# Placement of the output-projection matmul within the expert phase's TensorE unit loop, with line wrapping and a named constant in the attention phase

A Trainium2 kernel in raw Bass, reviewed for correctness before it was run.

## The reference

~~~python
import numpy as np
import jax
import jax.numpy as jnp
def _softmax(x, axis=-1):
    return jax.nn.softmax(x, axis=axis)
def _gelu(x):
    return jax.nn.gelu(x, approximate=True)
def _silu(x):
    return jax.nn.silu(x)
def _sigmoid(x):
    return jax.nn.sigmoid(x)
def _layernorm(x, axis=-1, eps=1e-05):
    m = jnp.mean(x, axis=axis, keepdims=True)
    v = jnp.var(x, axis=axis, keepdims=True)
    return (x - m) / jnp.sqrt(v + eps)
def _scatter_add(tgt, idx, src, axis=0):
    return tgt.at[idx].add(src)
def _segment_sum(src, seg, n):
    return jax.ops.segment_sum(src, seg, n)
kernel_name = 'mk_prb_d1_jaxref_r8_89347e'
def setup_inputs(seed: int=0):
    np.random.seed(seed)
    _w = jnp.asarray
    def _L0_attn_setup():
        import jax, jax.numpy as jnp
        import numpy as np
        import math
        B, L, H, D, HID = (2, 128, 16, 64, 128)
        def _rope_tables(seq_len, dim):
            inv_freq = 1.0 / 10000.0 ** (jnp.arange(0, dim, 2, dtype=jnp.float32) / dim)
            t = jnp.arange(seq_len, dtype=jnp.float32)
            freqs = jnp.outer(t, inv_freq)
            emb = jnp.concatenate([freqs, freqs], -1)
            return (jnp.cos(emb), jnp.sin(emb))
        def _rotate_half(x):
            x1, x2 = jnp.split(x, 2, axis=-1)
            return jnp.concatenate([-x2, x1], axis=-1)
        def _apply_rope(x, cos, sin):
            return x * cos + _rotate_half(x) * sin
        def _forward(x, w_qkv, w_o, log_p, log_a, w1, b1, w2, b2):
            Bx, Lx, _ = x.shape
            qkv = jnp.dot(x, w_qkv).reshape(Bx, Lx, 3, H, D)
            qkv = jnp.transpose(qkv, (2, 0, 3, 1, 4))
            q, k, v = (qkv[0], qkv[1], qkv[2])
            cos, sin = _rope_tables(Lx, D)
            cos, sin = (cos[None, None], sin[None, None])
            q = _apply_rope(q, cos, sin)
            k = _apply_rope(k, cos, sin)
            scale = 1.0 / math.sqrt(D)
            scores = jnp.einsum('bhid,bhjd->bhij', q, k) * scale
            pos = jnp.arange(Lx, dtype=jnp.float32)
            dist = jnp.abs(pos[None, :] - pos[:, None])
            p = jax.nn.softplus(log_p)
            a = jax.nn.softplus(log_a)
            kerple = -p * jnp.log1p(a * dist[None])
            attn_t = jnp.transpose(scores, (0, 2, 3, 1))
            kerple_t = jnp.broadcast_to(jnp.transpose(kerple, (1, 2, 0))[None], attn_t.shape)
            combined = jnp.concatenate([attn_t, kerple_t], axis=-1)
            hdn = jax.nn.gelu(jnp.dot(combined, w1) + b1, approximate=False)
            refined = jnp.dot(hdn, w2) + b2
            refined = jnp.transpose(refined, (0, 3, 1, 2))
            scores = scores + kerple[None] + refined
            causal = jnp.tril(jnp.ones((Lx, Lx), dtype=bool))
            scores = jnp.where(causal[None, None], scores, -jnp.inf)
            weights = jax.nn.softmax(scores, axis=-1)
            out = jnp.einsum('bhij,bhjd->bhid', weights, v)
            out = jnp.transpose(out, (0, 2, 1, 3)).reshape(Bx, Lx, H * D)
            return jnp.dot(out, w_o)
        key = jax.random.key(seed)
        ks = jax.random.split(key, 8)
        s = 0.02
        return {'x': jax.random.normal(ks[0], (B, L, HID), jnp.float32), 'w_qkv': jax.random.normal(ks[1], (HID, 3 * H * D), jnp.float32) * s, 'w_o': jax.random.normal(ks[2], (H * D, HID), jnp.float32) * s, 'log_p': jax.random.normal(ks[3], (H, 1, 1), jnp.float32) * 0.02, 'log_a': jax.random.normal(ks[4], (H, 1, 1), jnp.float32) * 0.02, 'w1': jax.random.normal(ks[5], (2 * H, 2 * H), jnp.float32) * s, 'b1': jnp.zeros((2 * H,), jnp.float32), 'w2': jax.random.normal(ks[6], (2 * H, H), jnp.float32) * s, 'b2': jnp.zeros((H,), jnp.float32)}
    _L0_attn_in = _L0_attn_setup()
    def _L0_ffn_setup():
        import jax, jax.numpy as jnp
        import numpy as np
        BS, L, D = (4, 256, 128)
        H, E, K = (8, 16, 2)
        HD = D // H
        I = 512 // H
        key = jax.random.key(seed)
        ks = jax.random.split(key, 10)
        s = lambda k, shp, fan: jax.random.normal(k, shp, jnp.float32) / np.sqrt(fan)
        return {'x': jax.random.normal(ks[0], (BS, L, D), jnp.float32), 'Wm': s(ks[1], (D, D), D), 'bm': jnp.zeros((D,), jnp.float32), 'expert_emb': jax.random.normal(ks[2], (HD, E), jnp.float32), 'W1': s(ks[3], (E, HD, I), HD), 'b1': jnp.zeros((E, I), jnp.float32), 'W2': s(ks[4], (E, I, HD), I), 'b2': jnp.zeros((E, HD), jnp.float32), 'Wo': s(ks[5], (D, D), D), 'bo': jnp.zeros((D,), jnp.float32)}
    _L0_ffn_in = _L0_ffn_setup()
    _d = {'L0_attn_x': _L0_attn_in['x'], 'L0_attn_w_qkv': _L0_attn_in['w_qkv'], 'L0_attn_w_o': _L0_attn_in['w_o'], 'L0_attn_log_p': _L0_attn_in['log_p'], 'L0_attn_log_a': _L0_attn_in['log_a'], 'L0_attn_w1': _L0_attn_in['w1'], 'L0_attn_b1': _L0_attn_in['b1'], 'L0_attn_w2': _L0_attn_in['w2'], 'L0_attn_b2': _L0_attn_in['b2'], 'L0_ffn_Wm': _L0_ffn_in['Wm'], 'L0_ffn_bm': _L0_ffn_in['bm'], 'L0_ffn_expert_emb': _L0_ffn_in['expert_emb'], 'L0_ffn_W1': _L0_ffn_in['W1'], 'L0_ffn_b1': _L0_ffn_in['b1'], 'L0_ffn_W2': _L0_ffn_in['W2'], 'L0_ffn_b2': _L0_ffn_in['b2'], 'L0_ffn_Wo': _L0_ffn_in['Wo'], 'L0_ffn_bo': _L0_ffn_in['bo']}
    _x0 = _d['L0_attn_x']
    _d['L0_attn_x'] = jax.random.normal(jax.random.fold_in(jax.random.key(seed), 1), (8, 512, 128), dtype=_x0.dtype)
    del _x0
    return _d
def reference(L0_attn_x, L0_attn_w_qkv, L0_attn_w_o, L0_attn_log_p, L0_attn_log_a, L0_attn_w1, L0_attn_b1, L0_attn_w2, L0_attn_b2, L0_ffn_Wm, L0_ffn_bm, L0_ffn_expert_emb, L0_ffn_W1, L0_ffn_b1, L0_ffn_W2, L0_ffn_b2, L0_ffn_Wo, L0_ffn_bo):
    def _L0_attn_ref(x, w_qkv, w_o, log_p, log_a, w1, b1, w2, b2):
        import jax, jax.numpy as jnp
        import numpy as np
        import math
        B, L, H, D, HID = (2, 128, 16, 64, 128)
        def _rope_tables(seq_len, dim):
            inv_freq = 1.0 / 10000.0 ** (jnp.arange(0, dim, 2, dtype=jnp.float32) / dim)
            t = jnp.arange(seq_len, dtype=jnp.float32)
            freqs = jnp.outer(t, inv_freq)
            emb = jnp.concatenate([freqs, freqs], -1)
            return (jnp.cos(emb), jnp.sin(emb))
        def _rotate_half(x):
            x1, x2 = jnp.split(x, 2, axis=-1)
            return jnp.concatenate([-x2, x1], axis=-1)
        def _apply_rope(x, cos, sin):
            return x * cos + _rotate_half(x) * sin
        def _forward(x, w_qkv, w_o, log_p, log_a, w1, b1, w2, b2):
            Bx, Lx, _ = x.shape
            qkv = jnp.dot(x, w_qkv).reshape(Bx, Lx, 3, H, D)
            qkv = jnp.transpose(qkv, (2, 0, 3, 1, 4))
            q, k, v = (qkv[0], qkv[1], qkv[2])
            cos, sin = _rope_tables(Lx, D)
            cos, sin = (cos[None, None], sin[None, None])
            q = _apply_rope(q, cos, sin)
            k = _apply_rope(k, cos, sin)
            scale = 1.0 / math.sqrt(D)
            scores = jnp.einsum('bhid,bhjd->bhij', q, k) * scale
            pos = jnp.arange(Lx, dtype=jnp.float32)
            dist = jnp.abs(pos[None, :] - pos[:, None])
            p = jax.nn.softplus(log_p)
            a = jax.nn.softplus(log_a)
            kerple = -p * jnp.log1p(a * dist[None])
            attn_t = jnp.transpose(scores, (0, 2, 3, 1))
            kerple_t = jnp.broadcast_to(jnp.transpose(kerple, (1, 2, 0))[None], attn_t.shape)
            combined = jnp.concatenate([attn_t, kerple_t], axis=-1)
            hdn = jax.nn.gelu(jnp.dot(combined, w1) + b1, approximate=False)
            refined = jnp.dot(hdn, w2) + b2
            refined = jnp.transpose(refined, (0, 3, 1, 2))
            scores = scores + kerple[None] + refined
            causal = jnp.tril(jnp.ones((Lx, Lx), dtype=bool))
            scores = jnp.where(causal[None, None], scores, -jnp.inf)
            weights = jax.nn.softmax(scores, axis=-1)
            out = jnp.einsum('bhij,bhjd->bhid', weights, v)
            out = jnp.transpose(out, (0, 2, 1, 3)).reshape(Bx, Lx, H * D)
            return jnp.dot(out, w_o)
        return _forward(x, w_qkv, w_o, log_p, log_a, w1, b1, w2, b2)
    def _L0_ffn_ref(x, Wm, bm, expert_emb, W1, b1, W2, b2, Wo, bo):
        import jax, jax.numpy as jnp
        import numpy as np
        BS, L, D = (4, 256, 128)
        H, E, K = (8, 16, 2)
        HD = D // H
        I = 512 // H
        bs, L_, d = x.shape
        h = x @ Wm + bm
        t = h.reshape(bs * L_ * H, HD)
        logits = t @ expert_emb
        w = jax.nn.softmax(logits, axis=-1)
        topw, topi = jax.lax.top_k(w, K)
        hmid = jax.nn.gelu(jnp.einsum('td,edi->tei', t, W1) + b1, approximate=False)
        eo = jnp.einsum('tei,eio->teo', hmid, W2) + b2
        sel = jnp.take_along_axis(eo, topi[:, :, None], axis=1)
        comb = (sel * topw[:, :, None]).sum(axis=1)
        out = comb.reshape(bs, L_, d)
        return out @ Wo + bo
    x = L0_attn_x
    xn = _layernorm(x, axis=-1)
    x = x + _L0_attn_ref(xn, L0_attn_w_qkv, L0_attn_w_o, L0_attn_log_p, L0_attn_log_a, L0_attn_w1, L0_attn_b1, L0_attn_w2, L0_attn_b2) + _L0_ffn_ref(xn, L0_ffn_Wm, L0_ffn_bm, L0_ffn_expert_emb, L0_ffn_W1, L0_ffn_b1, L0_ffn_W2, L0_ffn_b2, L0_ffn_Wo, L0_ffn_bo)
    return x
_drawn_inputs = setup_inputs
def setup_inputs(seed=0):
    import zlib
    import numpy as np
    out = dict(_drawn_inputs(seed))
    spreads = {'L0_attn_b1': (0.0, 0.8),
     'L0_attn_b2': (0.0, 2.0),
     'L0_ffn_bm': (0.0, 0.1),
     'L0_ffn_b1': (0.0, 0.1),
     'L0_ffn_b2': (0.0, 0.1),
     'L0_ffn_bo': (0.0, 0.1)}
    factors = {'L0_attn_w_qkv': 3.017,
     'L0_attn_w_o': 3.035,
     'L0_attn_log_p': 8.0,
     'L0_attn_log_a': 58.988,
     'L0_attn_w1': 8.0,
     'L0_attn_w2': 8.0}
    for name, (base, spread) in spreads.items():
        noise = np.random.default_rng([zlib.crc32(name.encode()), seed]).standard_normal(out[name].shape)
        drawn = base * np.exp(spread * noise) if base else spread * noise
        out[name] = jnp.asarray(drawn.astype(out[name].dtype))
    for name, factor in factors.items():
        out[name] = (out[name] * factor).astype(out[name].dtype)
    return out
~~~

## The kernel before

This version passed the check below.

Parts that the change does not touch are left out, as marked.

~~~python
from contextlib import ExitStack
import numpy as np
import concourse.bass as bass
from concourse import mybir
F32 = mybir.dt.float32
F32R = mybir.dt.float32r
ALU = mybir.AluOpType
ACT = mybir.ActivationFunctionType
AX = mybir.AxisListType.X
P = 128
B, L, D = 8, 512, 128
ROWS = B * L
BLOCKS = ROWS // P
H, HD = 16, 64
C = 2 * H
PAIRS = H // 2
QB = L // P
TQ = 8
TILES = P // TQ
HALF = TQ // 2
GT = 8
RING = 4
GROUPS = TILES // GT
GQ = GT * TQ
SCORES_BESIDE = (6, 6, 2, 2, 0, 0, 0, 0)
ROPE_BESIDE = (5, 6, 7)
LAG = 2
HIDS = 2
S, SD = 8, 16
E, I = 16, 64
EP = E // 2
CH = 512
CHUNKS = ROWS // CH
EPS = 1e-5
MASKED = -1e30
# ... lines 36 to 60 left out
def norm_and_gates(nc, x, Wm, bm, emb, c, xnT_dram, gT_dram):
    with ExitStack() as ctx:
        def sb(name, shape, dt=F32):
            return ctx.enter_context(nc.sbuf_tensor(name, shape, dt))
        def ps(name, shape):
            return ctx.enter_context(nc.psum_tensor(name, shape, F32))
        def sem(name):
            return ctx.enter_context(nc.semaphore(name))
        G = 4 * S
# ... lines 70 to 94 left out
        QUARTERS = 4
        KQ = BLOCKS // QUARTERS
# ... lines 97 to 115 left out
        N_CONST = 4 + S
# ... lines 117 to 119 left out
        def _(sp):
            sp.sem_inc(xT_stored, 16)
            sp.sem_inc(gT_stored, 16)
            for j in range(QUARTERS):
                sp.dma_start(x_all[:, KQ * j:KQ * (j + 1), :], x.rearrange("(k p) n -> p k n", p=P)
                             [:, KQ * j:KQ * (j + 1), :]).then_inc(x_loaded[j], 16)
            sp.dma_start(ident[:], c["c_ident"]).then_inc(consts, 16)
            sp.dma_start(wm[:], Wm).then_inc(consts, 16)
            sp.dma_start(bmc[:], bm.rearrange("(n a) -> n a", a=1)).then_inc(consts, 16)
            sp.dma_start(erev[:], c["c_erev"]).then_inc(consts, 16)
            sp.wait_ge(zeroed, 1)
            for s in range(S):
                sp.dma_start(emb_bd[s * SD:(s + 1) * SD, s * E:(s + 1) * E], emb).then_inc(consts, 16)
            sp.wait_ge(xT_ready, 2)
            sp.dma_start(xnT_dram[0], xT[:]).then_inc(xT_stored, 16)
# ... lines 135 to 154 left out
        def _(dve):
# ... lines 156 to 162 left out
            for j in range(QUARTERS):
                dve.wait_ge(x_loaded[j], 16)
                with dve.Fori(0, KQ - 1) as k:
                    nc.vector.bn_stats(stats[:, k + j * KQ, :], x_all[:, k + j * KQ, :])
# ... lines 167 to 180 left out
            LINKS = 12
# ... lines 182 to 224 left out
        def _(act):
# ... lines 226 to 229 left out
            nc.scalar.activation(small[:, 3, :], small[:, 1, :], ACT.Sqrt).then_inc(std_ready, 1)
            act.wait_ge(consts, 16 * N_CONST)
            def transpose_read(i):
                act.wait_ge(xT_stored, i * 16 + 16)
# ... lines 234 to 251 left out
        def _(pe):
            pe.sem_inc(xT_psum, 1)
            pe.sem_inc(lg_psum, 1)
            pe.sem_inc(gT_psum, 1)
            pe.wait_ge(consts, 16 * N_CONST)
            def logits(i):
                pe.wait_ge(xT_ready, i + 1)
# ... lines 259 to 263 left out
                pe.wait_ge(xT_ready, i + 2)
                nc.tensor.matmul(pH[:], wm[:], xT[:], start=True, stop=True).then_inc(hT_psum, 1)
                pe.wait_ge(diff_ready, i + 1)
                pe.wait_ge(hT_ready, i + 2)
# ... lines 268 to 283 left out
def experts(nc, x, Wm, bm, W1, b1, W2, b2, Wo, bo, c, xnT_dram, gT_dram, xf_dram):
    with ExitStack() as ctx:
        def sb(name, shape, dt=F32):
            return ctx.enter_context(nc.sbuf_tensor(name, shape, dt))
        def ps(name, shape):
            return ctx.enter_context(nc.psum_tensor(name, shape, F32))
        def sem(name):
            return ctx.enter_context(nc.semaphore(name))
        PARTS = 4
        SP = S // 2
        Q = 2 * SD
        UNITS = 2 * S
        EU = EP // 2
        HB, AB = 3, 8
        BEHIND = 3
# ... lines 299 to 354 left out
        N_SLOT = 2 * PARTS
        N_W1 = 2 * PARTS
        N_CONST = 1 + 2 + 2 + 1 + E // 2 + 1
        def over_chunks(eng, chunk):
# ... lines 359 to 361 left out
            chunk(CHUNKS - 2, 0, False)
            chunk(CHUNKS - 1, 1, True)
        block = ctx.enter_context(nc.Block())
        @block.sync
        def _(sp):
            sp.sem_inc(xf_stored, 16)
            sp.dma_start(xT[:], xnT_dram[0]).then_inc(xT_loaded, 16)
            for part in range(PARTS):
                sp.dma_start(wm_rep[:, :, part, :], Wm.rearrange("k (s q) -> k s q", q=Q)).then_inc(slot_consts, 16)
                sp.dma_start(bm_rep[part * Q:(part + 1) * Q, :], bm.rearrange("(s q) -> q s", q=Q),
                             allow_slow_non_contiguous=True).then_inc(slot_consts, 16)
            sp.wait_ge(zeroed, 1)
            for part in range(PARTS):
                for s in range(2):
                    r = part * Q + s * SD
                    sp.dma_start(w1f[r:r + SD, s, :].rearrange("d (e i) -> d e i", i=I),
                                 W1.rearrange("e d i -> d e i")).then_inc(w1_loaded, 16)
            sp.dma_start(self_[:], c["c_sel"].rearrange("p (u k) -> p u k", k=P)).then_inc(sel_loaded, 16)
            sp.dma_start(gT[:], gT_dram[0]).then_inc(gT_loaded, 16)
            sp.dma_start(ident[:], c["c_ident"]).then_inc(consts, 16)
            sp.wait_ge(zeroed, 2)
            w2v = W2.rearrange("(ep two) i o -> two i ep o", two=2)
            b1v = b1.rearrange("(ep two) i -> two i ep", two=2)
            for e in range(2):
                sp.dma_start(w2p[e * I:(e + 1) * I, :, e * SD:(e + 1) * SD], w2v[e]).then_inc(consts, 16)
                sp.dma_start(b1c[e * I:(e + 1) * I, :], b1v[e], allow_slow_non_contiguous=True).then_inc(consts, 16)
            sp.dma_start(b2c[:], b2.rearrange("(h e) o -> (e o) h", h=2), allow_slow_non_contiguous=True).then_inc(consts, 16)
            for e in range(E // 2):
                sp.dma_start(wo_rep[e * SD:(e + 1) * SD, :, :], Wo.rearrange("(s o) n -> o s n", o=SD))\
                    .then_inc(consts, 16)
            sp.dma_start(boc[:], bo.rearrange("(n a) -> n a", a=1)).then_inc(consts, 16)
            def chunk(n, par, last):
                if not last:
                    sp.wait_ge(t_psum, 4 * n + 4)
                    sp.dma_start(xT[:], xnT_dram[n + 1]).then_inc(xT_loaded, 16)
                    sp.wait_ge(g_split, n + 1)
                    sp.dma_start(gT[:], gT_dram[n + 1]).then_inc(gT_loaded, 16)
                sp.wait_ge(xf_ready, n + 1)
                sp.dma_start(xr[:], x.rearrange("(c k p) n -> c p k n", k=CH // P, p=P)[n]).then_inc(xr_loaded, 16)
                sp.wait_ge(xf_ready, n + 2)
                sp.dma_start(xf_dram.rearrange("(c k p) n -> c p k n", k=CH // P, p=P)[n], xf[:])\
                    .then_inc(xf_stored, 16)
            over_chunks(sp, chunk)
            sp.wait_ge(xf_stored, 16 * CHUNKS + 16)
        @block.gpsimd
        def _(pool):
            nc.gpsimd.memset(w1f[:], 0.0).then_inc(zeroed, 1)
            nc.gpsimd.memset(w2p[:], 0.0).then_inc(zeroed, 1)
            pool.wait_ge(sel_loaded, 16)
            nc.gpsimd.tensor_copy(selr[:], self_[:]).then_inc(weights, 1)
        @block.scalar
        def _(act):
# ... lines 414 to 419 left out
            for k in range(SP):
                slots(0, k)
            act.wait_ge(consts, 16 * N_CONST)
            def chunk(n, par, last):
                for u in range(UNITS):
                    for q in range(EU):
# ... lines 426 to 430 left out
                        nc.scalar.activation(hid[:, j % AB, :], p_hid[:, j % HB, :], ACT.Gelu,
                                             bias=b1c[:, ep:ep + 1]).then_inc(gelu_done, 1)
                    if not last and u % 2 == 0 and 2 <= u <= 8:
                        slots(n + 1, u // 2 - 1)
            over_chunks(act, chunk)
        @block.vector
        def _(dve):
# ... lines 438 to 467 left out
            split_gates(0, 0)
            dve.wait_ge(consts, 16 * N_CONST)
            def chunk(n, par, last):
                for u in range(UNITS):
# ... lines 472 to 477 left out
                    nc.vector.scalar_tensor_tensor(out=z[:, u % 2, :], in0=p_eo[:, u % 2, :],
                                                   scalar=b2c[:, u % 2:u % 2 + 1], in1=gs[:, u % 2, :],
                                                   op0=ALU.add, op1=ALU.mult).then_inc(z_ready, 1)
                    if not last and u % 2 == 0 and 2 <= u <= 8:
                        split_slots(n + 1, 1 - par, u // 2 - 1)
                    if not last and u == 10:
                        split_gates(n + 1, 1 - par)
                dve.wait_ge(wo_done, 16 * n + 16 + 2)
# ... lines 486 to 494 left out
        def _(pe):
# ... lines 496 to 499 left out
            def slots(n, k):
# ... lines 501 to 505 left out
                nc.tensor.matmul(p_m[:], wm_rep[:, k].rearrange("p a q -> p (a q)"), xT[:],
                                 start=True, stop=True).then_inc(t_psum, 1)
            for k in range(SP):
                slots(0, k)
            pe.wait_ge(consts, 16 * N_CONST)
            pe.wait_ge(weights, 3)
            def chunk(n, par, last):
                pe.wait_ge(g_split, n + 1)
                pe.wait_ge(tr_ready, 4 * n + 4 + 1)
                def down(j):
                    u, q = divmod(j, EU)
                    if q == 0:
                        pe.wait_ge(z_ready, 16 * n + u + 1)
                    pe.wait_ge(gelu_done, 64 * n + j + 1 + HB)
                    nc.tensor.matmul(p_eo[q * 2 * SD:(q + 1) * 2 * SD, u % 2, :], w2p[:, (u % 2) * EU + q, :],
                                     hid[:, j % AB, :], start=True, stop=True).then_inc(down_done, 1)
                def project(u):
                    if u == 0:
                        pe.wait_ge(yT_ready, n + 1)
                    pe.wait_ge(z_ready, 16 * n + u + 1 + 2)
                    nc.tensor.matmul(p_y[:], wo_rep[:, u // 2, :], z[:, u % 2, :],
                                     start=(u == 0), stop=(u == UNITS - 1)).then_inc(wo_done, 1)
                for u in range(UNITS):
                    s = u // 2
                    for q in range(EU):
                        j = EU * u + q
                        pe.wait_ge(gelu_done, 64 * n + (j + 1 if j >= HB else HB))
                        nc.tensor.matmul(p_hid[:, j % HB, :], w1r[:, s % 2, (u % 2) * EU + q, :],
                                         tr[:, par, s // 2, :], start=True, stop=True).then_inc(up_done, 1)
                        if j >= BEHIND:
                            down(j - BEHIND)
                        if q == 0 and u >= 2:
                            project(u - 2)
                        if q == 1:
                            pe.wait_ge(g_ready, 16 * n + u + 1)
                            nc.tensor.matmul(p_g[:], selr[:, u, :], g_hi[:, par, :], start=True, stop=False)
                            nc.tensor.matmul(p_g[:], selr[:, u, :], g_lo[:, par, :], start=False, stop=True)\
                                .then_inc(g_psum, 1)
                    if not last and u % 2 == 0 and 2 <= u <= 8:
                        slots(n + 1, u // 2 - 1)
                for j in range(EU * UNITS - BEHIND, EU * UNITS):
                    down(j)
                project(UNITS - 2)
                project(UNITS - 1)
                if not last:
                    pe.wait_ge(t_ready, 4 * n + 8)
                pe.wait_ge(yT_ready, n + 2)
                for k in range(CH // P):
                    last_t = nc.tensor.transpose(p_m[:, k * P:(k + 1) * P], yT[:, k * P:(k + 1) * P], ident[:])
                last_t.then_inc(y_psum, 1)
            over_chunks(pe, chunk)
def attention(nc, w_qkv, w_o, log_p, log_a, w1, b1, w2, b2, c, xnT_dram, xf_dram, out):
    with ExitStack() as ctx:
        def sb(name, shape, dt=F32):
            return ctx.enter_context(nc.sbuf_tensor(name, shape, dt))
        def ps(name, shape):
            return ctx.enter_context(nc.psum_tensor(name, shape, F32))
        def sem(name):
            return ctx.enter_context(nc.semaphore(name))
        HC = HALF * C
        HH = HALF * H
# ... lines 567 to 574 left out
        ker_mask = sb("ker_mask", [P, L])
        xa = sb("xa", [P, 2, RING, L])
        std = sb("std", [P, H, L + (QB - 1) * P])
        hid = sb("hid", [P, HIDS, 2, L])
        pr = sb("pr", [P, TILES, L])
        pT = sb("pT", [P, QB, H, GQ])
        vv = sb("vv", [P, QB, H * HD])
        kk = sb("kk", [P, PAIRS, L])
        raw = sb("raw", [P, 2, PAIRS, P])
        rot = sb("rot", [P, 2, PAIRS, P])
        xT = sb("a_xT", [P, QB, P])
        oT = sb("oT", [P, PAIRS, P])
        xf = sb("a_xf", [P, D])
        y = sb("y", [P, D])
        mx = sb("mx", [P, TILES])
        nmx = sb("nmx", [P, TILES])
        sums = sb("sums", [P, TILES])
        rsum = sb("rsum", [P, TILES])
        room = pT[:].rearrange("p k h n -> p (k h n)")
        dist, mask, ker = (room[:, k * L:(k + 1) * L] for k in range(3))
# ... lines 595 to 635 left out
        N_KER = 5
        N_CONST = 3 + 2 * 2 * HALF + HALF
        PROLOGUE = 4 + H + 4
        def fillers(ib, r, more):
            first = sum(SCORES_BESIDE[:r])
            n = 2 * (ib + 1)
# ... lines 642 to 665 left out
        UNITS, PER_BATCH = plan(False)
        UNITS_LAST, _ = plan(True)
# ... lines 668 to 689 left out
        def keys(ib, t):
            return slice(L - (ib + 1) * P, L - P + TQ * (t + 1))
        def std_keys(ib, n_keys):
            first = 0 if ib % 2 else L
            return slice(first, first + n_keys)
        def by_query(a):
            return a.rearrange("p (t i) -> p i t", i=TQ)
# ... lines 697 to 700 left out
        def _(sp):
# ... lines 702 to 710 left out
            sp.dma_start(cols[:, 1:2], by_head(log_a)).then_inc(ker_consts, 16)
            sp.dma_start(cols[:, 2:3], by_head(b2.rearrange("(n a) -> n a", a=1))).then_inc(ker_consts, 16)
            sp.dma_start(cols[:, 3:4], b1.rearrange("(n a) -> n a", a=1).unsqueeze(0).broadcast_to([HALF, C, 1]))\
                .then_inc(consts, 16)
            sp.dma_start(ident[:], c["c_ident"]).then_inc(consts, 16)
            def rotate():
                for h in range(4):
                    to, fr = h * 32, (h ^ 1) * 32
                    sp.dma_start(rot[to:to + 32], raw[fr:fr + 32]).then_inc(rot_loaded, 16)
            sp.wait_ge(gap_read, 4 + 2)
            rotate()
            sp.wait_ge(zeroed, 1)
            for i in range(HALF):
                sp.dma_start(w_down[i * C:(i + 1) * C, i * H:(i + 1) * H], w2).then_inc(consts, 16)
                for half in range(2):
                    for kind in range(2):
                        r = HH * (half ^ kind) + i * H
                        sp.dma_start(w_up[r:r + H, half, i * C:(i + 1) * C], w1[kind * H:(kind + 1) * H, :])\
                            .then_inc(consts, 16)
            sp.dma_start(wo[:], w_o.rearrange("(c k) n -> k c n", k=P)).then_inc(consts, 16)
            sp.wait_ge(ker_ready, 1)
            for r in range(RING):
                sp.dma_start(xa[HH:, 0, r, :], ker[:HH, :]).then_inc(ker_placed, 16)
                sp.dma_start(xa[:HH, 1, r, :], ker[HH:, :]).then_inc(ker_placed, 16)
            sp.wait_ge(ker_placed, 16 * 2 * RING)
            def load(b, ib, t):
                g = 64 * b + (16 * ib + t)
                n_keys = TQ * (16 * ib + t + 1)
                sp.wait_ge(up_done, g + 1)
                sp.wait_ge(sc_ready, g + 1)
                for half in range(2):
                    fr = P // 2 * half + t
                    sp.dma_start(xa[HH * half:HH * half + HH, half, t % RING, window(16 * ib + t)],
                                 std[fr:fr + 3 * TILES + 1:TILES, :, std_keys(ib, n_keys)]).then_inc(x_loaded[t % RING], 16)
            sp.sem_inc(y_stored, 16)
            sp.wait_ge(gap_read, 4 + H + 2)
            for t in range(RING):
                load(0, 0, t)
            sp.wait_ge(gap_read, PROLOGUE + 2)
            out_rows = out.rearrange("(b k p) n -> b k p n", k=QB, p=P)
            xf_rows = xf_dram.rearrange("(b k p) n -> b k p n", k=QB, p=P)
            def store(b, ib):
                if is_first(b, ib):
                    return
                sp.wait_ge(gap_read, unit(b, ib, "o")[0] + 1 + 2)
                sp.sem_inc(load_turn, 1)
                rows = out_rows[b, ib - 1] if ib else out_rows[b - 1, QB - 1]
                sp.dma_start(rows, y[:]).then_inc(y_stored, 16)
            def step(b, ib, last):
                more = not (last and ib == QB - 1)
                for t in range(RING, TILES):
                    load(b, ib, t)
                    if t == 5 and more:
                        if not is_first(b, ib):
                            sp.wait_ge(gap_read, unit(*before(b, ib), "qk", 3)[0] + 1 + 2)
                            sp.sem_inc(load_turn, 1)
                        rotate()
                    if t == 8 and not (last and ib >= QB - 2):
                        bn, ibn = ahead(b, ib, 2)
                        sp.dma_start(xT[:, ibn, :], xnT_dram[bn, :, ibn * P:(ibn + 1) * P]).then_inc(xT_loaded[ibn], 16)
                    if t == GT + RING - 1:
                        store(b, ib)
                        sp.dma_start(xf[:], xf_rows[b, ib]).then_inc(xf_loaded, 16)
                if more:
                    sp.wait_ge(gap_read, unit(b, ib, "pv0")[0] + 2)
                    sp.sem_inc(load_turn, 1)
                    for t in range(RING):
                        load(*ahead(b, ib, 1), t)
            over_batches(sp, step)
# ... lines 780 to 782 left out
        def _(pool):
            nc.gpsimd.memset(w_up[:], 0.0)
            nc.gpsimd.memset(w_down[:], 0.0).then_inc(zeroed, 1)
            nc.gpsimd.memset(pr[:], 0.0).then_inc(pr_zeroed, 1)
            pool.sem_inc(sc_ready, RING)
            pool.wait_ge(pr_zeroed, 1)
            pool.wait_ge(angles, 32)
            def rope_keys(b, ib):
                m = 4 * b + ib
                cs = slice(ib * P, (ib + 1) * P)
                pool.wait_ge(rot_loaded, 64 * m + 64)
                nc.gpsimd.tensor_tensor(raw[:, 1], raw[:, 1], wide(cos[:, cs]), ALU.mult).then_inc(kstep, 1)
                nc.gpsimd.tensor_tensor(rot[:, 1], rot[:, 1], wide(sin[:, cs]), ALU.mult).then_inc(kstep, 1)
                pool.wait_ge(kstep, 2 * m + 2)
                nc.gpsimd.tensor_tensor(kk[:, :, cs], raw[:, 1], rot[:, 1], ALU.add).then_inc(ropek, 1)
            rope_keys(0, 0)
            pool.wait_ge(ropek, 1)
            pool.wait_ge(tables, 1)
            def step(b, ib, last):
                more = not (last and ib == QB - 1)
                for t in range(TILES):
                    w, wx = keys(ib, t), window(16 * ib + t)
                    if t % GT == 0 and not is_first(b, ib):
                        if t:
                            pool.wait_ge(gap_read, unit(b, ib, "pv1")[0] + 2)
                        else:
                            pool.wait_ge(gap_read, unit(*before(b, ib), "pv0")[0] + 2)
                        pool.sem_inc(pool_turn, 1)
                    pool.wait_ge(x_loaded[t % RING], 32 * (64 // RING * b + (16 * ib + t) // RING) + 32)
                    for half in range(2):
                        r = slice(HH * half, HH * half + HH)
                        last_add = nc.gpsimd.tensor_tensor(pr[r, t, w], xa[r, half, t % RING, wx], ker_mask[r, wx],
                                                           ALU.add)
                    last_add.then_inc(sc_ready, 1)
                    if t == 7 and more:
                        pool.wait_ge(sc_ready, 64 * b + (16 * ib + t + 1) + RING)
                        pool.sem_inc(pool_turn, 1)
                        rope_keys(*ahead(b, ib, 1))
                        pool.wait_ge(ropek, 4 * b + (ib + 2))
                        pool.sem_inc(pool_turn, 1)
            over_batches(pool, step)
        @block.scalar
        def _(act):
            act.sem_inc(gelu_done, 2)
            act.wait_ge(ker_consts, 16 * N_KER)
            act.wait_ge(sp_abs, 1)
            nc.scalar.activation(cols[:, 6:8], cols[:, 4:6], ACT.Exp, scale=-1.0).then_inc(sp_exp, 1)
            act.wait_ge(sp_exp, 1)
            nc.scalar.activation(cols[:, 8:10], cols[:, 6:8], ACT.Ln, bias=1.0).then_inc(sp_ln, 1)
            act.wait_ge(sp_sum, 1)
            nc.scalar.activation(ker, dist, ACT.Ln, bias=1.0, scale=cols[:, 11:12]).then_inc(ker_ln, 1)
            act.wait_ge(consts, 16 * N_CONST)
            def step(b, ib, last):
                for G in range(GROUPS):
                    for t in range(GT * G, GT * G + GT):
                        g = 64 * b + (16 * ib + t)
                        n_keys = TQ * (16 * ib + t + 1)
                        act.wait_ge(down_done, 64 * b + (16 * ib + (t + 1 if t >= HIDS else HIDS)))
                        act.wait_ge(up_done, g + 1 + RING)
                        nc.scalar.activation(hid[:, t % HIDS, :, 0:n_keys], p_up[:, t % 2, :, 0:n_keys], ACT.Gelu,
                                             bias=cols[:, 3:4]).then_inc(gelu_done, 1)
                    act.wait_ge(nmx_ready, 8 * b + (2 * ib + G) + 1)
                    for t in range(GT * G, GT * G + GT):
                        nc.scalar.activation(pr[:, t, keys(ib, t)], pr[:, t, keys(ib, t)], ACT.Exp,
                                             bias=nmx[:, t:t + 1], accum_out=sums[:, t:t + 1]).then_inc(exp_done, 1)
            over_batches(act, step)
        @block.vector
        def _(dve):
            dve.sem_inc(logit_done, 2)
            dve.sem_inc(gap_read, 2)
            def score_read(at, h, ib):
                k, bank = at(h)
                n_keys = (ib + 1) * P
                dve.wait_ge(gap_fill, k + 1)
                nc.vector.tensor_scalar(std[:, h, std_keys(ib, n_keys)], p_gap[:, bank, 0:n_keys], HD ** -0.5, None,
                                        ALU.mult).then_inc(gap_read, 1)
            def qk_read(at, m):
                for j in range(4):
                    k, bank = at(j)
                    if j == 2 and (not isinstance(m, int) or m):
                        dve.wait_ge(ropek, m)
                    dve.wait_ge(gap_fill, k + 1)
                    nc.vector.tensor_copy(raw[:, j // 2, (j % 2) * 4:(j % 2) * 4 + 4, :],
                                          p_gap[:, bank, :].rearrange("p (c n) -> p c n", n=P)).then_inc(gap_read, 1)
            def rope_queries(b, ib, part):
                m = 4 * b + ib
                cs = slice(ib * P, (ib + 1) * P)
                if part < 2:
                    if part == 0:
                        dve.wait_ge(rot_loaded, 64 * m + 64)
                    v, table = ((raw, cos), (rot, sin))[part]
                    qs = v[:, 0].rearrange("p c (i t) -> p c i t", i=TQ)
                    qt = by_query(table[:, cs]).unsqueeze(1).broadcast_to([P, PAIRS, TQ, TILES])
                    nc.vector.tensor_tensor(qs, qs, qt, ALU.mult).then_inc(qstep, 1)
                else:
                    dve.wait_ge(qstep, 2 * m + 2)
                    nc.vector.tensor_tensor(raw[:, 0], raw[:, 0], rot[:, 0], ALU.add).then_inc(ropeq, 1)
            qk_read(lambda j: (j, j % 2), 0)
            dve.wait_ge(ker_consts, 16 * N_KER)
# ... lines 882 to 907 left out
            def transposed(at, n_blocks, u):
                four, kb = divmod(u, n_blocks)
                k, bank = at
                dve.wait_ge(gap_fill, k + 1)
                nc.vector.tensor_copy(pT[:, kb, :, 4 * TQ * four:4 * TQ * (four + 1)],
                                      p_gap[:, bank, :].rearrange("p (i h) -> p h i", h=H)).then_inc(gap_read, 1)
            def values(at, G):
                k, bank = at
                dve.wait_ge(gap_fill, k + 1)
                nc.vector.tensor_copy(oT[:, :, GQ * G:GQ * G + GQ],
                                      p_gap[:, bank, :].rearrange("p (c n) -> p c n", n=GQ)).then_inc(gap_read, 1)
            def output(b, ib):
# ... lines 920 to 922 left out
                dve.wait_ge(xf_loaded, 16 * n + 16)
                dve.wait_ge(gap_fill, k + 1)
                nc.vector.tensor_tensor(y[:], p_gap[:, bank, 0:D], xf[:], ALU.add).then_inc(gap_read, 1)
            def step(b, ib, last):
                more = not (last and ib == QB - 1)
                first = is_first(b, ib)
                def logits(t):
# ... lines 930 to 932 left out
                    dve.wait_ge(down_done, g + 1 + HIDS)
                    dve.wait_ge(sc_ready, g + 1 + RING)
                    dve.sem_inc(logit_turn, 1)
                    nc.vector.tensor_tensor_reduce(
# ... lines 937 to 939 left out
                def negate_maxima(G):
                    r = slice(GT * G, GT * G + GT)
                    dve.wait_ge(logit_done, 64 * b + (16 * ib + GT * G + GT) + 2)
                    nc.vector.tensor_scalar(nmx[:, r], mx[:, r], -1.0, None, ALU.mult).then_inc(nmx_ready, 1)
                def value_read(j):
                    k, bank = unit(b, ib, "v", j)
                    dve.wait_ge(gap_fill, k + 1)
                    nc.vector.tensor_copy(vv[:, ib, j * L:(j + 1) * L], p_gap[:, bank, :]).then_inc(gap_read, 1)
                for r in range(GT):
# ... lines 949 to 963 left out
                logits(GT - 2)
                logits(GT - 1)
                negate_maxima(0)
                value_read(0)
                if not first:
                    output(b, ib)
                value_read(1)
                for r in range(GT):
                    if r >= LAG:
                        logits(GT + r - LAG)
                    for kind, k in fillers(ib, r, more):
                        if kind == "scores":
                            score_read(lambda j: unit(b, ib, "scores", j), k, (ib + 1) % QB)
                        else:
                            transposed(unit(b, ib, "t0", k), ib + 1, k)
                    if r in (1, 2):
                        inverse_sums(b, ib, r - 1)
                        normalise(b, ib, r - 1)
                logits(TILES - 2)
                logits(TILES - 1)
                negate_maxima(1)
                values(unit(b, ib, "pv0"), 0)
                if not (last and ib >= QB - 2):
                    qk_read(lambda j: unit(b, ib, "qk", j), 4 * b + (ib + 2))
            over_batches(dve, step)
# ... lines 989 to 996 left out
        def _(pe):
            pe.sem_inc(up_done, RING)
            pe.sem_inc(down_done, HIDS)
            pe.wait_ge(wqkv_loaded, 16)
            def qk_unit(at, j, b, ib):
                k, bank = at(j)
                if j == 0:
                    pe.wait_ge(xT_loaded[ib], 16 * b + 16)
                pe.wait_ge(gap_read, k + 1)
                for i in range(4):
                    m = 4 * j + i
                    to, rows = p_gap[:, bank, i * P:(i + 1) * P], xT[:, ib, :]
                    if j < 2:
                        to, rows = to.rearrange("p (i t) -> p i t", i=TQ), by_query(rows)
                    last_mm = nc.tensor.matmul(to, wqkv[:, m * P:(m + 1) * P], rows, start=True, stop=True)
                last_mm.then_inc(gap_fill, 1)
            def scores_unit(at, h, b, ib):
                k, bank = at(h)
                if h == 0:
                    pe.wait_ge(ropeq, 4 * b + ib + 1)
                    pe.wait_ge(ropek, 4 * b + ib + 1)
                r = slice(HD * (h % 2), HD * (h % 2) + HD)
                n_keys = (ib + 1) * P
                pe.wait_ge(gap_read, k + 1)
                nc.tensor.matmul(p_gap[:, bank, 0:n_keys],
                                 raw[r, 0, h // 2, :], kk[r, h // 2, 0:n_keys], start=True, stop=True).then_inc(gap_fill, 1)
            for j in range(4):
                qk_unit(lambda j: (j, j % 2), j, 0, 0)
            for h in range(H):
                scores_unit(lambda j: (4 + j, j % 2), h, 0, 0)
            for j in range(4):
                qk_unit(lambda j: (4 + H + j, j % 2), j, 0, 1)
            pe.wait_ge(consts, 16 * N_CONST)
            pe.wait_ge(ker_placed, 16 * 2 * RING)
            def transpose(at, b, ib, G, u):
                four, kb = divmod(u, ib + 1)
                k, bank = at
                if kb == 0:
                    pe.wait_ge(norm_done, 64 * b + (16 * ib + GT * G + 4 * four + 4))
                pe.wait_ge(gap_read, k + 1)
                c0 = L - (ib + 1 - kb) * P
                for i in range(4):
                    last_mm = nc.tensor.transpose(p_gap[:, bank, i * P:(i + 1) * P],
                                                  pr[:, GT * G + 4 * four + i, c0:c0 + P], ident[:])
                last_mm.then_inc(gap_fill, 1)
            def values(at, n_blocks):
                k, bank = at
                pe.wait_ge(gap_read, k + 2)
                for i in range(PAIRS):
                    for kb in range(n_blocks):
                        for r in range(2):
                            h = 2 * i + r
                            last_mm = nc.tensor.matmul(
                                p_gap[HD * r:HD * r + HD, bank, i * GQ:(i + 1) * GQ],
                                vv[:, kb, h * HD:(h + 1) * HD], pT[:, kb, h, :],
                                start=(kb == 0), stop=(kb == n_blocks - 1))
                last_mm.then_inc(gap_fill, 1)
            def output(b, ib):
                k, bank = unit(b, ib, "o")
                pe.wait_ge(gap_read, k + 2 - (ib < QB))
                for i in range(PAIRS):
                    last_mm = nc.tensor.matmul(p_gap[:, bank, 0:D], oT[:, i, :], wo[:, i, :],
                                               start=(i == 0), stop=(i == PAIRS - 1))
                last_mm.then_inc(gap_fill, 1)
            def step(b, ib, last):
                more = not (last and ib == QB - 1)
                first = is_first(b, ib)
                def up(t):
                    g = 64 * b + (16 * ib + t)
                    n_keys = TQ * (16 * ib + t + 1)
                    pe.wait_ge(x_loaded[t % RING], 32 * (64 // RING * b + (16 * ib + t) // RING) + 32)
                    pe.wait_ge(gelu_done, g + 1)
                    for half in range(2):
                        last_mm = nc.tensor.matmul(p_up[:, t % 2, half, 0:n_keys], w_up[:, half, :],
                                                   xa[:, half, t % RING, window(16 * ib + t)], start=True, stop=True)
                    last_mm.then_inc(up_done, 1)
                def down(t):
                    g = 64 * b + (16 * ib + t)
                    n_keys = TQ * (16 * ib + t + 1)
                    pe.wait_ge(logit_done, g + 1)
                    pe.wait_ge(gelu_done, g + 1 + 2)
                    for half in range(2):
                        last_mm = nc.tensor.matmul(p_down[HH * half:HH * half + HH, t % 2, 0:n_keys], w_down[:],
                                                   hid[:, t % HIDS, half, 0:n_keys], start=True, stop=True)
                    last_mm.then_inc(down_done, 1)
                def v_unit(j):
# ... lines 1083 to 1085 left out
                    nc.tensor.matmul(p_gap[:, bank, :], xT[:, ib, :], wqkv[:, v0:v0 + L], start=True, stop=True)\
                        .then_inc(gap_fill, 1)
                for r in range(GT):
                    up(r)
# ... lines 1090 to 1122 left out
def build(nc, a, c, out):
    xnT_dram = nc.dram_tensor("xnT_scratch", [CHUNKS, D, CH], F32, kind="Internal").ap()
    gT_dram = nc.dram_tensor("gT_scratch", [CHUNKS, P, CH], F32, kind="Internal").ap()
    xf_dram = nc.dram_tensor("xf_scratch", [ROWS, D], F32, kind="Internal").ap()
# ... lines 1127 to 1134 left out
_INS = ["L0_attn_x", "L0_attn_w_qkv", "L0_attn_w_o", "L0_attn_log_p", "L0_attn_log_a", "L0_attn_w1", "L0_attn_b1",
        "L0_attn_w2", "L0_attn_b2", "L0_ffn_Wm", "L0_ffn_bm", "L0_ffn_expert_emb", "L0_ffn_W1", "L0_ffn_b1",
        "L0_ffn_W2", "L0_ffn_b2", "L0_ffn_Wo", "L0_ffn_bo"]
def kernel(**inputs):
# ... lines 1139 to 1144 left out
    for name in _INS:
        a = _np.ascontiguousarray(inputs[name])
        arrays[f"in_{name}"] = a
        args[name] = nc.dram_tensor(f"in_{name}", a.shape, _mybir.dt.from_np(a.dtype), kind="ExternalInput").ap()
    for name, a in shape_constants().items():
        a = _np.ascontiguousarray(a)
        arrays[name] = a
        consts[name] = nc.dram_tensor(name, a.shape, _mybir.dt.from_np(a.dtype), kind="ExternalInput").ap()
    out = nc.dram_tensor("out_0", (B, L, D), _mybir.dt.float32, kind="ExternalOutput").ap()
# ... lines 1154 to 1157 left out
~~~

## The change

The expert phase accumulates its output projection over 16 units, with each unit's `project` issued two units late so that VectorE has time to form `z`. The change issues that projection beside the third up-matmul of the unit instead of the first. TensorE then has two more up/down steps and the gate-selection matmuls to run before it needs `z`. The remaining edits wrap long lines and write the GpSimd rope point as `GT - 1`.

~~~diff
--- before.py
+++ after.py
@@ -384,9 +384,10 @@
             b1v = b1.rearrange("(ep two) i -> two i ep", two=2)
             for e in range(2):
                 sp.dma_start(w2p[e * I:(e + 1) * I, :, e * SD:(e + 1) * SD], w2v[e]).then_inc(consts, 16)
                 sp.dma_start(b1c[e * I:(e + 1) * I, :], b1v[e], allow_slow_non_contiguous=True).then_inc(consts, 16)
-            sp.dma_start(b2c[:], b2.rearrange("(h e) o -> (e o) h", h=2), allow_slow_non_contiguous=True).then_inc(consts, 16)
+            sp.dma_start(b2c[:], b2.rearrange("(h e) o -> (e o) h", h=2), allow_slow_non_contiguous=True)\
+                .then_inc(consts, 16)
             for e in range(E // 2):
                 sp.dma_start(wo_rep[e * SD:(e + 1) * SD, :, :], Wo.rearrange("(s o) n -> o s n", o=SD))\
                     .then_inc(consts, 16)
             sp.dma_start(boc[:], bo.rearrange("(n a) -> n a", a=1)).then_inc(consts, 16)
@@ -533,9 +534,9 @@
                         nc.tensor.matmul(p_hid[:, j % HB, :], w1r[:, s % 2, (u % 2) * EU + q, :],
                                          tr[:, par, s // 2, :], start=True, stop=True).then_inc(up_done, 1)
                         if j >= BEHIND:
                             down(j - BEHIND)
-                        if q == 0 and u >= 2:
+                        if q == 2 and u >= 2:
                             project(u - 2)
                         if q == 1:
                             pe.wait_ge(g_ready, 16 * n + u + 1)
                             nc.tensor.matmul(p_g[:], selr[:, u, :], g_hi[:, par, :], start=True, stop=False)
@@ -740,9 +741,10 @@
                 sp.wait_ge(sc_ready, g + 1)
                 for half in range(2):
                     fr = P // 2 * half + t
                     sp.dma_start(xa[HH * half:HH * half + HH, half, t % RING, window(16 * ib + t)],
-                                 std[fr:fr + 3 * TILES + 1:TILES, :, std_keys(ib, n_keys)]).then_inc(x_loaded[t % RING], 16)
+                                 std[fr:fr + 3 * TILES + 1:TILES, :, std_keys(ib, n_keys)])\
+                        .then_inc(x_loaded[t % RING], 16)
             sp.sem_inc(y_stored, 16)
             sp.wait_ge(gap_read, 4 + H + 2)
             for t in range(RING):
                 load(0, 0, t)
@@ -813,9 +815,9 @@
                         r = slice(HH * half, HH * half + HH)
                         last_add = nc.gpsimd.tensor_tensor(pr[r, t, w], xa[r, half, t % RING, wx], ker_mask[r, wx],
                                                            ALU.add)
                     last_add.then_inc(sc_ready, 1)
-                    if t == 7 and more:
+                    if t == GT - 1 and more:
                         pool.wait_ge(sc_ready, 64 * b + (16 * ib + t + 1) + RING)
                         pool.sem_inc(pool_turn, 1)
                         rope_keys(*ahead(b, ib, 1))
                         pool.wait_ge(ropek, 4 * b + (ib + 2))
@@ -1018,9 +1020,10 @@
                 r = slice(HD * (h % 2), HD * (h % 2) + HD)
                 n_keys = (ib + 1) * P
                 pe.wait_ge(gap_read, k + 1)
                 nc.tensor.matmul(p_gap[:, bank, 0:n_keys],
-                                 raw[r, 0, h // 2, :], kk[r, h // 2, 0:n_keys], start=True, stop=True).then_inc(gap_fill, 1)
+                                 raw[r, 0, h // 2, :], kk[r, h // 2, 0:n_keys], start=True, stop=True)\
+                    .then_inc(gap_fill, 1)
             for j in range(4):
                 qk_unit(lambda j: (j, j % 2), j, 0, 0)
             for h in range(H):
                 scores_unit(lambda j: (4 + j, j % 2), h, 0, 0)
~~~

## The check

The check is the build for the chip, then a run in the instruction-level simulator with its race detector on. The run must end, and the outputs must be finite and agree with the reference within bounds. The ways it can end:

A. it passes
B. a data race: two accesses to the same memory (SBUF, PSUM or DRAM) that nothing orders, a PSUM bank conflict among them
C. a semaphore race: a wait that different increments can meet, or an increment or clear that is not ordered with a wait and can change what the wait sees
D. deadlock or hang: instructions wait on each other for ever, whether the build finds the cycle, the simulator stops, or the run times out
E. NaN or inf turns up in an output or on the way
F. wrong values: finite, but they differ from the reference by more than the check allows
G. a read of memory that was never written or still holds another tile's data, or an access out of bounds
H. the build refuses the kernel: no space, an operand or instruction that the hardware rules do not allow, or a check of the builder such as low-precision accumulation
I. the chip stops the program with an error

## The review, before the run

Only one edit changes the instruction stream. `t == GT - 1` equals the old `t == 7`, since `GT = 8` and nothing shown in `attention` rebinds it. The other hunks move `.then_inc(...)` behind a backslash on the same call, with the same semaphore and amount.

**New TensorE order.** EU = 8 // 2 = 4, UNITS = 16, BEHIND = 3. In unit u:
- q=0 runs up(4u) and down(4u-3).
- q=1 runs up(4u+1), down(4u-2) and the p_g pair.
- q=2 runs up(4u+2), down(4u-1) and now project(u-2).
- q=3 runs up(4u+3) and down(4u).

**Counts.** The guard `q == 2 and u >= 2` fires once per unit for u = 2..15, giving project(0..13). The tail issues 14 and 15. That is still 16 `wo_done` increments per chunk, which matches `dve.wait_ge(wo_done, 16 * n + 16 + 2)` with an initial credit of 2. The order of projections is unchanged, so `start=(u == 0)`, `stop=(u == UNITS - 1)` and the summation order are unchanged too.

**z read after write.** project(u-2) waits `z_ready >= 16n + (u-2) + 1 + 2 = 16n+u+1`, which means z(u-2) is written. The wait moved with the matmul.

**z write after read.** z(u) overwrites the slot project(u-2) reads. The DVE waits above it are not shown. Even without a direct `wo_done` wait, z(u) needs all four downs of unit u. The last, down(4u+3), is issued at unit u+1, q=2, after project(u-2) at unit u, q=2. TensorE matmuls complete in program order, so `down_done` covers it.

**p_eo reuse.** Previously project(u-2) at q=0 made TensorE see z(u-2) early. The p_eo writes at q=0..2 of unit u belong to unit u-1, already guarded at unit u-1, q=3. down(4u) at q=3 has its own `pe.wait_ge(z_ready, 16 * n + u + 1)`. Nothing borrowed the moved wait.

**p_g.** Its matmuls now precede project(u-2), but they wait on `g_ready` themselves. The old z(u-2) wait could not have covered DVE's read for unit u-1. The p_g start/stop pair is contiguous at q=1, so project does not split it.

**p_hid, hid, p_m.** The first two use `gelu_done`, `up_done` and `down_done`, all unchanged. `slots(n + 1, ...)` comes after the whole q loop, hence after project in both versions.

**p_y across chunks.** project(0) waits `yT_ready >= n+1`. TensorE already waited for that value before the preceding chunk's final transposes. The 512-column fp32 outputs are one bank each: three for p_hid, two for p_eo, and one each for p_g, p_m and p_y, which fits eight banks. The open p_y group is therefore not cleared by another group's start.

**Cycles of waits.** project(u-2) needs z(u-2), which needs down(4u-5) from unit u-1, q=2, and project(u-4) from unit u-2, q=2. Both are earlier on TensorE. DVE's slot splitting before z(u-2) depends at most on slots issued at the end of an earlier unit. At u=15, z(15) needs project(13), issued at q=2, and down(63) in the tail. project(14) and project(15) follow.

**Least trusted place.** The unseen DVE waits at the head of its unit loop deserve the least trust. If DVE required project(u-1) before copying p_g(u), TensorE would block at unit u+1, q=1 on `g_ready`, before the moved project(u-1) at q=2. That would be a deadlock. The two-slot `z[:, u % 2, :]` and the credit of 2 seen in the closing wait instead fit a wait of `16n+u+1`, meaning project(u-2). With that wait, even placed before the p_g copy, the chain closes: TensorE reaches unit u, q=2 needing only copy(u-1) and z(u-2).

**Semaphore ownership.** In the code shown, `wo_done` is raised only by TensorE and `z_ready` only by VectorE, apart from starting credits. No new mix of increments can meet a wait.

**Build and numerics.** Operands, shapes, dtypes and instruction count are the same as in the passing version.

Chances: A 94%, B 1.5%, C 0.7%, D 2.2%, E 0.2%, F 0.7%, G 0.2%, H 0.4%, I 0.1%.

Forecast: A

## The result

The version passed the check.

## Which parts matter

Each of these was run through the same check:

- the change without its part at lines 388 to 388 (from `sp.dma_start(b2c[:], b2.rearrange("(h e) o -> (e o) h", h=2), allow_sl`) of the kernel before: passed the check
- the change without its part at lines 744 to 744 (from `std[fr:fr + 3 * TILES + 1:TILES, :, std_keys(ib, n_keys)]).then_inc(x_`) of the kernel before: passed the check
- the change without its part at lines 1022 to 1022 (from `raw[r, 0, h // 2, :], kk[r, h // 2, 0:n_keys], start=True, stop=True).`) of the kernel before: passed the check

## Why

**What changed for the machine.** Three hunks only move a `.then_inc` behind a backslash. `if t == GT - 1 and more:` equals the old `t == 7`, because `GT = 8`. The one edit that reorders instructions is `if q == 2 and u >= 2:` before `project(u - 2)`.

**Increments of `wo_done`.** The new guard fires once in each unit from u = 2 to u = 15, giving projections 0 to 13. `project(UNITS - 2)` and `project(UNITS - 1)` add the last two. That is 16 per chunk, as before, which matches `dve.wait_ge(wo_done, 16 * n + 16 + 2)` if the starting credit is 2. Writing `u > 2` would have lost project(0), the only one with `start=(u == 0)`, and left the count one short (not run).

**Reading `z` after its write.** The wait sits inside `project`: `pe.wait_ge(z_ready, 16 * n + u + 1 + 2)`. For project(u-2) the value is 16n+u+1. One step later, at q = 3, `down` handles j = 4u and waits for the same value through `pe.wait_ge(z_ready, 16 * n + u + 1)`. The moved wait is therefore met just before TensorE needs it anyway.

**Overwriting `z`.** z(u) reuses the slot that project(u-2) reads. z(u) also reads `p_eo`, whose last input is down(4u+3). For u up to 14 that is issued in unit u+1 at q = 2, since 4(u+1)+2-3 = 4u+3. For u = 15 it is down(63) in the tail. Project(u-2) comes earlier in TensorE's stream, in unit u at q = 2. The closing wait's `+ 2` also fits a direct wait on project(u-2).

**Cycles of waits.** Project(u-2) needs z(u-2), whose last input down(4u-5) is issued in unit u-1 at q = 2. That lies before the projection in TensorE's order, four steps back where it used to be two. z(u-2) also needs project(u-4), in unit u-2 at q = 2, earlier still.

A close slip is `project(u - 1)` at q = 1. TensorE would wait there for z(u-1), while down(4u-1), which z(u-1) needs, stands later in TensorE's own stream at q = 2. That would be a deadlock (not run).

**PSUM accumulation.** The `p_y` group stays open across a chunk while other matmuls use `start=True`. The Trainium skill (PSUM — Partial Sum Buffer) says such a start clears the written bits of a whole bank in the quadrants written, so `p_y` needs its own bank. Judging by the indices, since the declarations are left out, with 512 fp32 columns per output `p_hid` takes three banks, `p_eo` two, and `p_g`, `p_m` and `p_y` one each, eight in all. The move alters the interleaving and not the banks. The `p_g` pair stays whole inside q = 1.

**What the runs settle.** The kernel before passed with the projection at q = 0, and this version passed at q = 2. The three runs that leave out a line wrap also passed. They keep the same instruction stream, so they say nothing more about the move. No run isolates the move or the `GT - 1` edit. Which VectorE wait protects the `z` slot, and whether the race detector relied on `wo_done` or on `down_done`, is not settled.

## On a chip

The check measures no time, so whether the later projection keeps TensorE busier on a chip is open. The Trainium skill (TensorE: Matmul & The Clock Gate) ties the array's clock to recent activity, so only a profile on hardware would tell.

## The review in hindsight

The forecast was right. The deciding step was the new TensorE order written out by q, followed by "Even without a direct `wo_done` wait, z(u) needs all four downs of unit u." This rests the overwrite of `z` on the `down` that `p_eo` itself demands, together with TensorE's program order, so it does not need a VectorE wait on `wo_done`.

The paragraph on the least trusted place named an arrangement that would have hung: a wait on project(u-1) before the `p_g` copy. It set this aside by inference from the two-slot `z` and the `+ 2` in the closing wait. The run agrees with that inference, since such a wait would have stopped the program.

The review had both halves of a shorter argument and did not join them. It gave 16n+u+1 as the wait of project(u-2) and again as the wait of down(4u) at q = 3. Setting the two side by side shows that the move delays the wait only to the step before TensorE needs the same value.

## What to carry to other kernels

When an instruction is moved inside an engine's loop, list that engine's new order step by step and recount every semaphore the instruction raises, the tail included. Then check two things for its operands: the producer's last input must still come earlier in the same engine's stream, and the next overwrite by another engine must still wait for the completion of the moved instruction, or of a later one on an engine that completes in program order, as TensorE's matmuls do. Check also whether a neighbouring instruction had relied on the wait that moved along, and whether a wait that the engine now reaches before the moved instruction depends, through another engine, on that instruction. Runs that only undo line wraps leave the instruction stream alone and add nothing about the reordering to what the full run shows.
